# A change to a kernel

A Trainium2 kernel in Tile for eight cores. Each change is traced through the code before it is run; then its result is given, and at the end why.

## The inputs

From the reference program:

~~~python
kernel_name = 'mk_sandwich_d1_jaxref_r2_320b6b'
~~~

The reference program's inputs, by name, type and shape, before any split over the cores:

~~~text
L0_attn_x: bfloat16 [8, 1024, 512]
L0_attn_Wq: bfloat16 [512, 512]
L0_attn_bq: bfloat16 [512]
L0_attn_Wk: bfloat16 [512, 512]
L0_attn_bk: bfloat16 [512]
L0_attn_Wv: bfloat16 [512, 512]
L0_attn_bv: bfloat16 [512]
L0_attn_Wo: bfloat16 [512, 512]
L0_attn_bo: bfloat16 [512]
L0_ffn_weight: bfloat16 [512, 512]
~~~

## The kernel

This version passes the check below.

~~~python
import ml_dtypes
import numpy as np
import concourse.bass as bass
import concourse.tile as tile
from concourse import mybir
from concourse.libnrt import (
    PhysicalAddress,
    get_dma_mask_from_physical,
    logical_to_physical_core_id,
)
DT = mybir.dt
A = mybir.AluOpType
AF = mybir.ActivationFunctionType
AX = mybir.AxisListType
F32, BF, FP = DT.float32, DT.bfloat16, DT.float16
D, T, NT, NH = 512, 1024, 8, 16
EPS = 1e-5
QS = float(1.0 / np.sqrt(32.0))
MAGIC = 1536.0
SAFE = 22.0
ORDER = """
ln0 ln1 wq wk wv qk00 v0 v1 v2 v3 at000 at001 qk10 ln2 at100 at101 qk20 ln3 at200 at201 qk30 at300 at301 nm00 nm10 qk01 qk11 qk21 qk31 nm01 nm11 bd gu v4 v5 v6 v7 co br te cf t0 t1 t2 t3 at010 at011 at110 at111 at210 at211 at310 at311 t4 t5 t6 t7
"""
MODEW = 2
def input_shard_spec():
    return {"L0_attn_x": (("core_a", "core_b", "hbm"), None, None)}
def _hadamard():
    h = np.array([[1.0]])
    while h.shape[0] < D // 2:
        h = np.block([[h, h], [h, -h]])
    return h
def _bf_consts():
    ident = np.eye(128)
    had = _hadamard().reshape(2, 128, 256).transpose(1, 0, 2).reshape(128, D)
    sel = np.zeros((128, 128))
    sel[0:2, :] = 1.0
    p, q = np.arange(128)[:, None], np.arange(64)[None, :]
    m = np.where(p >= 64, (p - 64 <= q), True).astype(np.float64)
    blk = (np.arange(128)[:, None] // 32 == np.arange(32)[None, :] // 8).astype(np.float64)
    one = np.ones((128, 32))
    return np.concatenate([ident, sel, blk, one] + [m] * 8 + [had], axis=1).astype(ml_dtypes.bfloat16)
def _causal_decay():
    d = np.arange(128)[:, None] + 896 - np.arange(1920)[None, :]
    return np.where(d >= 0, -d.astype(np.float64), -60000.0).astype(np.float16)
def _f_consts():
    p = np.arange(128, dtype=np.float64)
    c = np.zeros((128, 8), np.float32)
    c[:, 0] = p - 96
    c[:, 2] = EPS
    c[:, 3] = -MAGIC
    c[:, 4] = np.log(1e-5 * np.sqrt(512.0))
    c[:, 5] = MAGIC
    return c
class Sched:
    ENG = "PADG"
    def __init__(self, rings):
        self.free = {e: 0.0 for e in self.ENG}
        self.mode = ""
        self.rings = rings
        self.rel = {t: [] for t in rings}
        self.ev = {}
        self.live = []
        self.n = 0
        self.busy = {}
        self.log = []
    def add(self, gen, prio=None):
        self.n += 1
        self.live.append([gen, next(gen), self.n if prio is None else prio])
    def _cand(self, r, prio):
        rdy = r["rdy"]
        for n in r["need"]:
            if n not in self.ev:
                return None
            rdy = max(rdy, self.ev[n])
        for t in set(r["alloc"]):
            n = r["alloc"].count(t)
            held = sum(q is None for q in self.rel[t])
            done = sorted(q for q in self.rel[t] if q is not None)
            k = len(done) - (self.rings[t] - held - n)
            if k > len(done):
                return None
            if k > 0:
                rdy = max(rdy, done[k - 1])
        best = None
        for e, c in r["eng"].items():
            if e == "P" and r["mode"] != self.mode:
                c += 0.11
            st = max(rdy, self.free[e])
            if best is None or st + c < best[2]:
                best = (st, prio + MODEW * (e == "P" and r["mode"] != self.mode), st + c, e)
        return best
    def run(self, until=None):
        while self.live:
            best = None
            for it in self.live:
                c = self._cand(it[1], it[2])
                if c and (best is None or c[:2] < best[0][:2]):
                    best = (c, it)
            assert best, [(it[2], it[1]) for it in self.live]
            (st, _, end, e), it = best
            r = it[1]
            self.free[e] = end
            self.busy[e] = self.busy.get(e, 0.0) + end - st
            self.log.append((st, end, e, it[0].__name__, it[2]))
            if e == "P":
                self.mode = r["mode"]
            hs = []
            for t in r["alloc"]:
                self.rel[t].append(None)
                hs.append((t, len(self.rel[t]) - 1))
            for t, k in r["free"]:
                self.rel[t][k] = end + LAT
            for n in r["sets"]:
                self.ev[n] = end + LAT
            try:
                it[1] = it[0].send((e, end + LAT, hs))
            except StopIteration:
                self.live.remove(it)
LAT = 0.15
def R(eng, cost=None, rdy=0.0, need=(), alloc=(), free=(), mode="f", sets=()):
    return dict(
        eng=eng if isinstance(eng, dict) else {eng: cost},
        rdy=rdy, need=list(need), alloc=list(alloc), free=list(free), mode=mode, sets=list(sets),
    )
def kernel(tc: tile.TileContext, ins: dict, outs: list) -> None:
    nc = tc.nc
    v, g_, a, pe, sp = nc.vector, nc.gpsimd, nc.scalar, nc.tensor, nc.sync
    out = outs[0]
    x = ins["L0_attn_x"][0].rearrange("(t p) d -> p t d", p=128)
    cb = nc.inline_tensor(_bf_consts(), name="cbf")
    cf = nc.inline_tensor(_f_consts(), name="cf32")
    cd = nc.inline_tensor(_causal_decay(), name="cdecay")
    with (
        tc.tile_pool(name="w", bufs=1) as w,
        tc.tile_pool(name="k", bufs=3) as k,
        tc.tile_pool(name="psm", bufs=8, space=bass.MemoryType.PSUM) as psm,
    ):
        def ps(shape, dt=F32, name="m"):
            return psm.tile(shape, dt, name=name, tag="m")
        recv = [w.tile([128, 7, D], BF, name=f"recv{t}") for t in range(NT)]
        with tc.collective(
            replica_groups=[list(range(8))], shared_outs=[r[:] for r in recv], sems=NT
        ) as cc:
            a.preload_act_table_set("natural_log_exp_and_others")
            cbt = w.tile([128, 320 + 512 + D], BF, name="cbt")
            cft = w.tile([128, 8], F32, name="cft")
            xs = [w.tile([128, 2, D], BF, name=f"x{i}", tag="xr", bufs=4) for i in range(4)]
            W = {n: k.tile([128, 4, D], BF, name="W" + n, tag="Wn", bufs=4) for n in "qkvof"}
            dram = {n: ins[f] for n, f in dict(q="L0_attn_Wq", k="L0_attn_Wk", v="L0_attn_Wv", o="L0_attn_Wo", f="L0_ffn_weight").items()}
            bcol = {n: w.tile([128, 4], BF, name="b" + n) for n in "qkv"}
            bo0 = w.tile([128, D], BF, name="bo0")
            def wload(n, eng):
                eng.dma_start(out=W[n][:], in_=dram[n].rearrange("(a p) i -> p a i", p=128))
            sp.dma_start(out=xs[0][:], in_=x[:, 0:2, :])
            a.dma_start(out=cbt[:, 0:320], in_=cb[:, 0:320])
            wload("q", sp)
            sp.dma_start(out=xs[1][:], in_=x[:, 2:4, :])
            a.dma_start(out=cft[:], in_=cf[:, :])
            for n in "qkv":
                a.dma_start(out=bcol[n][:], in_=ins["L0_attn_b" + n].rearrange("(c p) -> p c", p=128))
            wload("k", sp)
            wload("v", sp)
            sp.dma_start(out=xs[2][:], in_=x[:, 4:6, :])
            sp.dma_start(out=xs[3][:], in_=x[:, 6:8, :])
            sp.dma_start(out=cbt[:, 320:], in_=cb[:, 320:])
            wload("o", sp)
            wload("f", sp)
            g_.memset(bo0[:], 0.0)
            sp.dma_start(out=bo0[0:1, :], in_=ins["L0_attn_bo"][None, :])
            S = Sched(dict(m=8, T=8, T3=6, P=3, sq=1, u=2))
            for n, t in dict(x0=3.2, Wq=4.9, x1=5.7, Wk=7.5, Wv=9.1, x2=10.0, x3=10.8, msk=11.3, Wo=12.9, Wf=14.6).items():
                S.ev[n] = t
            S.free = dict(P=2.0, A=2.0, D=2.0, G=2.0)
            identb = cbt[:, 0:128]
            sel = cbt[:, 128:256]
            blk = cbt[:, 256:288]
            one = cbt[:, 288:289]
            msk = cbt[:, 320:832]
            had = cbt[:, 832:].rearrange("p (c d) -> p c d", c=2)
            identh = w.tile([128, 128], FP, name="identh")
            v.tensor_copy(identh[:], identb)
            bD, _, cEps, cNM, cLF, cM = (cft[:, i : i + 1] for i in range(6))
            def evac(e, out, in_):
                if e == "A":
                    a.copy(out, in_)
                else:
                    v.tensor_copy(out, in_)
            def evac_bias(e, out, in_, bias, scale=1.0):
                if e == "A":
                    a.activation(out, in_, AF.Identity, bias=bias, scale=scale)
                elif scale == 1.0:
                    v.tensor_scalar(out, in_, bias, None, A.add)
                else:
                    v.tensor_scalar(out, in_, scale, bias, A.mult, A.add)
            WT = {n: w.tile([128, 4, D], BF if n in "qkvf" else FP, name="WT" + n) for n in "qkvof"}
            def wprep(n):
                for c2 in range(2):
                    _, t, (m,) = yield R("P", 0.62, need=["W" + n], alloc="m")
                    p_ = ps([128, 2, D], BF, name="wtp")
                    for j in range(2):
                        for o in range(4):
                            pe.transpose(p_[:, j, o * 128 : o * 128 + 128], W[n][:, o, (2 * c2 + j) * 128 : (2 * c2 + j) * 128 + 128], identb)
                    e, t, _ = yield R(dict(A=0.9, D=0.6), rdy=t, free=[m], sets=[f"WT{n}{c2}"])
                    evac(e, WT[n][:, 2 * c2 : 2 * c2 + 2, :], p_[:])
            negc = w.tile([128, 2], BF, name="negc")
            g_.memset(negc[:], -1.0 / D)
            def center(n, src, need):
                t = 0.0
                sm = k.tile([128, D], FP, name="sm", tag="sm", bufs=2)
                for o in range(3):
                    _, t, _ = yield R("G", 1.15, rdy=t, need=need)
                    g_.tensor_tensor(sm[:], sm[:] if o else src[:, 0, :], src[:, o + 1, :], A.add)
                _, t, (m,) = yield R("P", 0.3, rdy=t, alloc="m")
                pm = ps([128, 4, 2])
                for c in range(4):
                    pe.matmul(pm[:, c, :], sm[:, c * 128 : c * 128 + 128], negc[:], start=True, stop=True)
                mu = k.tile([128, 4, 2], F32, name="mu", bufs=2)
                _, tm, _ = yield R("D", 0.13, rdy=t, free=[m])
                v.tensor_copy(mu[:], pm[:])
                for c in range(4):
                    _, t, (m,) = yield R("P", 0.33, alloc="m")
                    p_ = ps([128, D], BF, name="wop")
                    for o in range(4):
                        pe.transpose(p_[:, o * 128 : o * 128 + 128], src[:, o, c * 128 : c * 128 + 128], identb)
                    e, t, _ = yield R(dict(A=0.48, D=0.34), rdy=max(t, tm), free=[m], sets=[f"WT{n}{c}"])
                    evac_bias(e, WT[n][:, c, :], p_[:], mu[:, c, 0:1])
            mv = w.tile([128, NT, 2], F32, name="mv1")
            lnv = w.tile([128, NT], F32, name="lnv")
            r1 = w.tile([128, NT], F32, name="r1")
            sgx = w.tile([128, NT], F32, name="sgx")
            e1 = w.tile([128, NT], F32, name="e1")
            xn = w.tile([128, NT, D], FP, name="xn")
            xT = [w.tile([128, 4, 512], FP, name=f"xT{h}", tag="xT", bufs=2) for h in range(2)]
            def ln1(i):
                sl = slice(2 * i, 2 * i + 2)
                _, t, _ = yield R("D", 1.4, need=[f"x{i}"])
                for t_ in (2 * i, 2 * i + 1):
                    st = k.tile([128, 6], F32, name="st1")
                    v.bn_stats(st[:], xs[i][:, t_ % 2, :])
                    v.bn_aggr(mv[:, t_, :], st[:])
                _, t, _ = yield R("A", 0.35, rdy=t)
                a.activation(lnv[:, sl], mv[:, sl, 1], AF.Ln, bias=cEps)
                a.activation(r1[:, sl], lnv[:, sl], AF.Exp, scale=-0.5)
                _, t, _ = yield R("D", 0.66, rdy=t)
                for t_ in (2 * i, 2 * i + 1):
                    v.tensor_scalar(xn[:, t_, :], xs[i][:, t_ % 2, :], mv[:, t_, 0:1], r1[:, t_ : t_ + 1], A.subtract, A.mult)
                _, t, (m,) = yield R("P", 0.62, rdy=t, alloc="m")
                p_ = ps([128, 2, 4, 128], FP, name="xtp")
                for j in range(2):
                    for c in range(4):
                        pe.transpose(p_[:, j, c, :], xn[:, 2 * i + j, c * 128 : c * 128 + 128], identh[:])
                e, t, _ = yield R(dict(A=0.9, D=0.6), rdy=t, free=[m], sets=[f"xT{i}"])
                dst = xT[i // 2][:, :, (i % 2) * 256 : (i % 2) * 256 + 256].rearrange("p c (j t) -> p j c t", j=2)
                evac(e, dst, p_[:])
                yield R("A", 0.19, rdy=t, sets=[f"sgx{i}"])
                a.activation(sgx[:, sl], lnv[:, sl], AF.Exp, scale=0.5)
                yield R("G", 0.32, rdy=t, sets=[f"e1{i}"])
                g_.tensor_tensor(e1[:, sl], r1[:, sl], r1[:, sl], A.mult)
                g_.tensor_scalar(e1[:, sl], e1[:, sl], EPS, None, A.mult)
            bqs = w.tile([128, 4], F32, name="bqs")
            bkf = w.tile([128, 4], F32, name="bkf")
            QA = w.tile([128, 4, 2, 512], FP, name="QA")
            QT = [[QA[:, g, h, :] for h in range(2)] for g in range(4)]
            KA = w.tile([128, 4, 2, 576], FP, name="KA")
            KT = [[KA[:, g, h, :] for h in range(2)] for g in range(4)]
            VA = w.tile([128, NT, NH, 33], FP, name="VA")
            V1 = [VA[:, t, :, :] for t in range(NT)]
            V2 = [w.tile([128, NH, 33], FP, name=f"V2{t}") for t in range(NT)]
            for t in range(NT):
                g_.memset(V1[t][:, :, 32:33], 1.0)
            g_.memset(V2[0][0:64, :, :], 0.0)
            for g in range(4):
                g_.memset(KT[g][0][:, 0:64], 0.0)
            g_.tensor_copy(bkf[:], bcol["k"][:])
            g_.tensor_scalar(bqs[:], bcol["q"][:], QS, None, A.mult)
            def qk(g, h):
                xn_ = [f"xT{2 * h}", f"xT{2 * h + 1}"]
                _, t, (m, m2) = yield R("P", 1.06, need=xn_ + ["WTq0", "WTq1"], alloc="mm")
                q_ = ps([128, 512])
                for c in range(4):
                    pe.matmul(q_[:], WT["q"][:, c, g * 128 : g * 128 + 128], xT[h][:, c, :], start=c == 0, stop=c == 3)
                tq = t
                _, t, _ = yield R("P", 1.06, need=["WTk0", "WTk1"])
                k_ = ps([128, 512])
                for c in range(4):
                    pe.matmul(k_[:], WT["k"][:, c, g * 128 : g * 128 + 128], xT[h][:, c, :], start=c == 0, stop=c == 3)
                e, _, _ = yield R(dict(A=0.48, D=0.66), rdy=tq, free=[m], sets=[f"Q{g}{h}"])
                evac_bias(e, QT[g][h][:], q_[:], bqs[:, g : g + 1], QS)
                need = [f"K{g}0"] if h else []
                e, t, _ = yield R(dict(A=0.48, D=0.66), rdy=t, need=need, free=[m2], sets=[] if h else [f"K{g}{h}"])
                evac_bias(e, KT[g][h][:, 64:], k_[:], bkf[:, g : g + 1])
                if h == 1:
                    _, t, _ = yield R("G", 0.2, rdy=t, sets=[f"K{g}{h}"])
                    g_.tensor_copy(KT[g][1][:, 0:64], KT[g][0][:, 512:576])
            def vproj(t):
                _, t_, (m,) = yield R("P", 1.06, need=[f"xT{t // 2}", "WTv0", "WTv1"], alloc="m")
                p_ = ps([128, 512])
                for c in range(4):
                    pe.matmul(p_[:], xT[t // 4][:, c, (t % 4) * 128 : (t % 4) * 128 + 128], WT["v"][:, c, :], start=c == 0, stop=c == 3)
                e, t_, _ = yield R(dict(A=0.48, D=0.66), rdy=t_, free=[m])
                evac(e, V1[t][:, :, 0:32], p_[:].rearrange("p (h d) -> p h d", h=NH))
                S.ev[f"V{t}"] = t_ + 2.6
                sp.dma_start(out=V2[t][64:128, :, :], in_=V1[t][0:64, :, :])
                if t + 1 < NT:
                    sp.dma_start(out=V2[t + 1][0:64, :, :], in_=V1[t][64:128, :, :])
            OA = w.tile([128, NT + 4, D], FP, name="OA")
            bad = {}
            On = [OA[:, 4 * h : 4 * h + 4, :] for h in range(2)]
            def att(g, h, pr, extra=()):
                _, t, (s0, s1, pb) = yield R("P", 0.42, need=[f"Q{g}{h}", f"K{g}{h}"] + ["safe"] * h, alloc=["m", "m", "P"], mode="r")
                P = k.tile([128, 2, 8, 64], BF, name="P", bufs=3)
                s = [ps([128, 8, 64], name="s") for i in range(2)]
                for qb in range(8):
                    for i in range(2):
                        r = slice(32 * (2 * pr + i), 32 * (2 * pr + i) + 32)
                        pe.matmul(s[i][:, qb, :], KT[g][h][r, qb * 64 : qb * 64 + 128], QT[g][h][r, qb * 64 : qb * 64 + 64], start=True, stop=True)
                for i in range(2):
                    _, t, _ = yield R("A", 0.48, rdy=t, free=[s1 if i else s0])
                    a.activation(P[:, i, :, :], s[i][:], AF.Exp, bias=bD)
                e, t, _ = yield R(dict(D=0.62, G=2.2), rdy=t, need=["msk"])
                Pf = P[:].rearrange("p i m q -> p i (m q)")
                (v if e == "D" else g_).tensor_tensor(Pf, Pf, msk.unsqueeze(1).broadcast_to([128, 2, 512]), A.mult)
                _, t, (m,) = yield R("P", 0.6, rdy=t, need=[f"V{4 * h + j}" for j in range(4)], alloc="m", free=[pb], mode="c")
                o = ps([128, 4, 2, 33])
                for qb in range(8):
                    for i in range(2):
                        hd = 4 * g + 2 * pr + i
                        vv = V1 if qb % 2 else V2
                        e = qb % 2
                        pe.matmul(o[64 * e : 64 * e + 64, qb // 2, i, :], P[:, i, qb, :], vv[4 * h + qb // 2][:, hd, :], start=True, stop=True)
                _, t, _ = yield R("D", 0.45, rdy=t, free=[m], sets=[f"O{g}{h}{pr}"])
                rd = k.tile([128, 4, 2], F32, name="rd")
                v.reciprocal(rd[:], o[:, :, :, 32])
                h0 = (4 * g + 2 * pr) * 32
                dst = OA[:, bass.ds(bad["r"] * 4 + 4, 4), h0 : h0 + 64] if h else OA[:, 0:4, h0 : h0 + 64]
                dst = dst.rearrange("p t (i d) -> p t i d", i=2)
                v.tensor_tensor(dst, o[:, :, :, 0:32], rd[:].unsqueeze(3).broadcast_to([128, 4, 2, 32]), A.mult)
            nm = w.tile([128, 4], F32, name="nm")
            flag = w.tile([1, 1], DT.int32, name="flag")
            def norms(i, h):
                X = KT if i else QT
                off = 64 if i else 0
                sqs, hq = [], None
                for g in range(4):
                    _, t, hs = yield R("G", 1.15, need=[f"{'QK'[i]}{g}{h}"], alloc=[] if g else ["sq"])
                    hq = hq or hs[0]
                    sq = k.tile([128, 512], BF, name="sq", tag="sq", bufs=4)
                    src = X[g][h][:, off : off + 512]
                    g_.tensor_tensor(sq[:], src, src, A.mult)
                    sqs.append(sq)
                _, t, (m,) = yield R("P", 0.4, rdy=t, alloc="m", mode="n", free=[hq])
                p_ = ps([128, 512], name="nrm")
                for g in range(4):
                    pe.matmul(p_[32 * g : 32 * g + 32, :], blk, sqs[g][:], start=True, stop=True, tile_position=(0, 32 * g))
                _, t, _ = yield R("D", 0.6, rdy=t, free=[m], sets=[f"nm{i}{h}"])
                v.tensor_reduce(nm[:, 2 * i + h : 2 * i + h + 1], p_[:], AX.X, A.max)
            def bound():
                _, t, _ = yield R("D", 0.4, need=[f"nm{i}{h}" for i in range(2) for h in range(2)])
                c = k.tile([128, 4], F32, name="bc", bufs=1)
                ok = k.tile([128, 1], BF, name="ok", bufs=1)
                v.tensor_tensor(c[:, 0:2], nm[:, 0:4:2], nm[:, 1:4:2], A.max)
                v.tensor_tensor(c[:, 2:3], c[:, 0:1], c[:, 1:2], A.mult)
                v.tensor_scalar(ok[:], c[:, 2:3], SAFE * SAFE, None, A.is_le)
                _, t, (m,) = yield R("P", 0.15, rdy=t, alloc="m")
                p_ = ps([1, 1], name="okp")
                pe.matmul(p_[:], ok[:], one, start=True, stop=True)
                _, t, _ = yield R("D", 0.15, rdy=t, free=[m], sets=["flag"])
                v.tensor_scalar(flag[:], p_[:], 127.5, None, A.is_lt)
            def full_attention():
                tbl = k.tile([128, 1920], FP, name="tbl", tag="Wn", bufs=4)
                a.dma_start(out=tbl[:], in_=cd[:, :])
                Qf = QA[:].rearrange("p g h q -> p (g h q)")
                Kf = KA[:].rearrange("p g h q -> p (g h q)")
                Vf = VA[:].rearrange("p t h d -> p t (h d)")
                Of = OA[:].rearrange("p t d -> p (t d)")
                with tc.For_i(0, 4) as g, tc.For_i(0, NT) as t:
                    Qm = k.tile([128, 4, 128], FP, name="Qm", tag="T3", bufs=6)
                    v.memset(Qm[:], 0.0)
                    for i in range(4):
                        r = slice(32 * i, 32 * i + 32)
                        v.tensor_copy(Qm[r, i, :], Qf[r, bass.ds(g * 1024 + t * 128, 128)])
                    for i in range(4):
                        sc_ = k.tile([128, 1024], F32, name="fs", tag="Wn", bufs=4)
                        for j in range(2):
                            p_ = ps([128, 512], name="fsp")
                            pe.matmul(p_[:], Qm[:, i, :], Kf[:, bass.ds(g * 1152 + (576 * j + 64), 512)], start=True, stop=True)
                            v.tensor_tensor(sc_[:, 512 * j : 512 * j + 512], p_[:], tbl[:, bass.ds(t * -128 + (896 + 512 * j), 512)], A.add)
                        mx = k.tile([128, 4], F32, name="mx")
                        v.tensor_reduce(mx[:, 0:1], sc_[:], AX.X, A.max)
                        v.tensor_scalar(mx[:, 1:2], mx[:, 0:1], -1.0, None, A.mult)
                        P = k.tile([128, 1024], BF, name="fP", tag="P", bufs=3)
                        a.activation(P[:], sc_[:], AF.Exp, bias=mx[:, 1:2])
                        p_ = ps([128, 8, 128], BF, name="fpt")
                        for kt in range(8):
                            pe.transpose(p_[:, kt, :], P[:, kt * 128 : kt * 128 + 128], identb)
                        PT = k.tile([128, 8, 128], BF, name="fPT", tag="P", bufs=3)
                        a.copy(PT[:], p_[:])
                        o = ps([128, 33], name="fo")
                        for kt in range(8):
                            pe.matmul(o[:], PT[:, kt, :], Vf[:, kt, bass.ds(g * 132 + 33 * i, 33)], start=kt == 0, stop=kt == 7)
                        v.reciprocal(mx[:, 2:3], o[:, 32:33])
                        v.tensor_scalar(Of[:, bass.ds(t * 512 + g * 128 + 32 * i, 32)], o[:, 0:32], mx[:, 2:3], None, A.mult)
            def guard():
                need = [f"O{g}0{pr}" for g in range(4) for pr in range(2)]
                yield R("P", 0.2, need=need + ["flag"], sets=["safe"])
                for e in "PAD":
                    S.free[e] = max(S.free[e], S.ev["flag"]) + 1.8
                S.ev["safe"] = S.free["P"]
                E = mybir.EngineType
                bad["r"] = nc.values_load(flag[0:1, 0:1], engines=(E.PE, E.Activation, E.DVE, E.SP, E.Pool), min_val=0, max_val=1)
                with tc.If(bad["r"] > 0, preferred_fallthrough_block=False):
                    full_attention()
            brow = w.tile([128, D], FP, name="brow")
            def bias_row():
                _, t, hu = yield R("D", 0.4, need=["WTo3"], alloc="uu")
                bvb = k.tile([128, 4, 128], BF, name="bvb", tag="u", bufs=2)
                v.tensor_copy(bvb[:], bcol["v"][:].unsqueeze(2).broadcast_to([128, 4, 128]))
                _, t, (m,) = yield R("P", 1.32, rdy=t, need=[f"WTo{c}" for c in range(4)], alloc="m")
                p_ = ps([128, D])
                for c in range(4):
                    pe.matmul(p_[:], bvb[:, c, :], WT["o"][:, c, :], start=c == 0, stop=False)
                pe.matmul(p_[:], sel, bo0[:], start=False, stop=True)
                st = k.tile([128, 6], F32, name="stb")
                m_ = k.tile([128, 2], F32, name="mvb")
                _, t, _ = yield R("D", 2.3, rdy=t, free=[m] + hu, sets=["brow"])
                v.bn_stats(st[:], p_[:])
                v.bn_aggr(m_[:], st[:])
                full = w.tile([128, D], F32, name="bfull")
                hi = k.tile([128, D], FP, name="bhi", tag="u", bufs=2)
                v.tensor_scalar(full[:], p_[:], m_[:, 0:1], None, A.subtract)
                v.tensor_copy(hi[:], full[:])
                v.tensor_tensor(brow[:], full[:], hi[:], A.subtract)
                v.tensor_copy(brow[0:1, :], hi[0:1, :])
            tt = k.tile([128, 4, D], BF, name="tt", tag="Wn", bufs=4)
            def tern():
                sc = w.tile([128, 4], F32, name="sc")
                th = w.tile([128, 4], F32, name="th")
                nth = w.tile([128, 4], F32, name="nth")
                t = 0.0
                for o in range(4):
                    _, t, _ = yield R("D", 0.6, rdy=t, need=["Wf"])
                    v.tensor_reduce(sc[:, o : o + 1], W["f"][:, o, :], AX.X, A.add, apply_absolute_value=True)
                _, t, _ = yield R("D", 0.25, rdy=t)
                v.tensor_scalar(sc[:], sc[:], 1.0 / D, 1e-5, A.mult, A.max)
                v.tensor_scalar(th[:], sc[:], 0.5, None, A.mult)
                v.tensor_scalar(nth[:], sc[:], -0.5, None, A.mult)
                for o in range(4):
                    _, t, hu = yield R("D", 0.65, rdy=t, alloc="u")
                    u = k.tile([128, D], BF, name="u", tag="u", bufs=2)
                    v.tensor_scalar(u[:], W["f"][:, o, :], nth[:, o : o + 1], sc[:, o : o + 1], A.is_lt, A.mult)
                    v.tensor_scalar(tt[:, o, :], W["f"][:, o, :], th[:, o : o + 1], sc[:, o : o + 1], A.is_gt, A.mult)
                    _, t, _ = yield R("G", 1.15, rdy=t, sets=[f"tt{o}"], free=hu)
                    g_.tensor_tensor(tt[:, o, :], tt[:, o, :], u[:], A.subtract)
            resp = {}
            def res(t):
                if t // 2 not in resp:
                    resp[t // 2] = w.tile([128, 2, D], BF, name=f"res{t // 2}", tag="xr", bufs=4)
                return resp[t // 2][:, t % 2, :]
            def tail(ts):
                n = len(ts)
                t0 = ts[0]
                h = t0 // 4
                Rn = range(n)
                sl = slice(t0, t0 + n)
                ct = 0.31 * n
                ce = dict(A=0.07 + 0.42 * n, D=0.07 + 0.27 * n)
                def trans(src, name):
                    p_ = ps([128, n, 4, 128], FP, name=name + "p")
                    for i in Rn:
                        for c in range(4):
                            pe.transpose(p_[:, i, c, :], src(i)[:, c * 128 : c * 128 + 128], identh[:])
                    return p_, k.tile([128, n, 4, 128], FP, name=name, tag="T3", bufs=6)
                need = ["safe"] + [f"O{g}{h}{pr}" for g in range(4) for pr in range(2)]
                _, t, (m, T, q3) = yield R("P", ct, need=need, alloc=["m", "T", "T3"])
                p_, OT = trans(lambda i: On[h][:, ts[i] % 4, :], "OT")
                e, t, _ = yield R(ce, rdy=t, free=[m])
                evac(e, OT[:], p_[:])
                ss = k.tile([128, 16, n], F32, name="ss", bufs=8)
                ys, ms, ta = [], [], []
                tq = t
                for i in Rn:
                    _, t, hs = yield R("P", 1.32, rdy=tq, need=["brow"] + [f"WTo{c}" for c in range(4)], alloc=[] if i else "m" * n, free=[q3] if i == n - 1 else [])
                    ms += hs
                    y = ps([128, D], name="y")
                    pe.matmul(y[:], sel, brow[:], start=True, stop=False)
                    for c in range(4):
                        pe.matmul(y[:], OT[:, i, c, :], WT["o"][:, c, :], start=False, stop=c == 3)
                    ys.append(y)
                    _, t, _ = yield R("A", 0.58, rdy=t)
                    junk = k.tile([128, D], BF, name="junk", tag="junk", bufs=2)
                    a.activation(junk[:], y[:], AF.Square, accum_out=ss[:, 0, i : i + 1])
                _, t, _ = yield R("A", 0.35, rdy=t)
                a.activation(ss[:, 1, :], ss[:, 0, :], AF.Ln, bias=cEps, scale=1.0 / D)
                a.activation(ss[:, 2, :], ss[:, 1, :], AF.Exp, scale=-0.5)
                if ("xm", h) not in resp:
                    resp["xm", h] = w.tile([128, 4, D], FP, name=f"xm{h}", tag="xT", bufs=2)
                xm = resp["xm", h][:, t0 % 4 : t0 % 4 + n, :]
                for i in Rn:
                    _, t, _ = yield R("D", 0.68 if i else 0.8, rdy=t, free=[ms[i]])
                    if i == 0:
                        v.tensor_tensor(ss[:, 2, :], ss[:, 2, :], r1[:, sl], A.mult)
                    v.scalar_tensor_tensor(xm[:, i, :], ys[i][:], ss[:, 2, i : i + 1], xn[:, ts[i], :], A.mult, A.add)
                tx = t
                bf = k.tile([128, n, 2, D // 2], FP, name="bf", tag="bq", bufs=8)
                _, t, _ = yield R("D", 0.14 + 0.28 * n, rdy=t)
                xh_ = xm.rearrange("p n (c d) -> p n c d", c=2)
                v.tensor_tensor(bf[:, :, 0, :], xh_[:, :, 0, :], xh_[:, :, 1, :], A.add)
                v.tensor_tensor(bf[:, :, 1, :], xh_[:, :, 0, :], xh_[:, :, 1, :], A.subtract)
                _, t, (m, q3) = yield R("P", ct, rdy=t, alloc=["m", "T3"])
                p_, xmT = trans(lambda i: bf[:, i, :, :].rearrange("p c d -> p (c d)"), "xmT")
                e, tT, _ = yield R(ce, rdy=t, free=[m])
                evac(e, xmT[:], p_[:])
                for i in Rn:
                    _, t, _ = yield R("A", 0.62, rdy=tx)
                    junk2 = k.tile([128, D], BF, name="junk2", tag="junk", bufs=2)
                    a.activation(junk2[:], xm[:, i, :], AF.Square, accum_out=ss[:, 3, i : i + 1])
                _, t, _ = yield R("D", 0.12, rdy=t, need=[f"e1{j // 2}" for j in ts])
                v.scalar_tensor_tensor(ss[:, 4, :], ss[:, 3, :], 1.0 / D, e1[:, sl], A.mult, A.add)
                _, tl, _ = yield R("A", 0.35, rdy=t)
                a.activation(ss[:, 5, :], ss[:, 4, :], AF.Ln)
                a.activation(ss[:, 6, :], ss[:, 5, :], AF.Exp, bias=cLF, scale=0.5)
                _, t, sb = yield R("P", 0.56 * n, rdy=tT, alloc="m" * n, need=["msk"], free=[q3])
                xh2 = [ps([128, D], name="xh") for i in Rn]
                for i in Rn:
                    for c in range(4):
                        pe.matmul(xh2[i][:, (c // 2) * 256 : (c // 2) * 256 + 256], xmT[:, i, c, :], had[:, c % 2, :], start=c % 2 == 0, stop=c % 2 == 1)
                _, t, _ = yield R("D", 0.08 + 0.55 * n, rdy=t)
                for i in Rn:
                    v.tensor_reduce(ss[:, 7, i : i + 1], xh2[i][:], AX.X, A.max, apply_absolute_value=True)
                _, t, _ = yield R("D", 0.3, rdy=max(t - LAT, tl))
                v.tensor_tensor(ss[:, 8, :], ss[:, 7, :], ss[:, 6, :], A.max)
                v.tensor_scalar(ss[:, 8, :], ss[:, 8, :], 1.0 / 7.0, None, A.mult)
                v.reciprocal(ss[:, 9, :], ss[:, 8, :])
                qm = k.tile([128, n, D], FP, name="qm", tag="bq", bufs=8)
                for i in Rn:
                    e, t, _ = yield R(dict(D=0.66, A=0.62), rdy=t, free=[sb[i]])
                    if e == "D":
                        v.tensor_scalar(qm[:, i, :], xh2[i][:], ss[:, 9, i : i + 1], MAGIC, A.mult, A.add)
                    else:
                        a.activation(qm[:, i, :], xh2[i][:], AF.Identity, bias=cM, scale=ss[:, 9, i : i + 1])
                _, t, (m, q3) = yield R("P", ct, rdy=t, alloc=["m", "T3"])
                p_, qT = trans(lambda i: qm[:, i, :], "qT")
                _, t, _ = yield R("D", 0.07 + 0.27 * n, rdy=t, free=[m])
                v.tensor_scalar(qT[:], p_[:], -MAGIC, 7.0, A.add, A.min)
                tT = t
                yield R("D", 0.26)
                v.tensor_tensor(ss[:, 10, :], ss[:, 9, :], ss[:, 9, :], A.mult)
                v.tensor_tensor(ss[:, 11, :], ss[:, 10, :], ss[:, 4, :], A.mult)
                if ("x1", h) not in resp:
                    resp["x1", h] = k.tile([128, 4, D], FP, name=f"x1{h}", tag="Wn", bufs=4)
                x1 = resp["x1", h][:, t0 % 4 : t0 % 4 + n, :]
                f2, sb = [], []
                for i in Rn:
                    _, t, hs = yield R("P", 1.06, rdy=tT, need=[f"WTf{c}" for c in range(4)], alloc="m", free=[q3] if i == n - 1 else [])
                    sb += hs
                    f2.append(ps([128, D], name="f"))
                    for c in range(4):
                        pe.matmul(f2[i][:], qT[:, i, c, :], WT["f"][:, c, :], start=c == 0, stop=c == 3)
                    yield R("A", 0.54)
                    a.activation(x1[:, i, :], xm[:, i, :], AF.Identity, bias=mv[:, ts[i], 0:1], scale=sgx[:, ts[i] : ts[i] + 1])
                    _, t, _ = yield R("A", 0.58, rdy=t)
                    junk3 = k.tile([128, D], BF, name="junk3", tag="junk", bufs=2)
                    a.activation(junk3[:], f2[i][:], AF.Square, accum_out=ss[:, 12, i : i + 1])
                _, t, _ = yield R("D", 0.12, rdy=t)
                v.scalar_tensor_tensor(ss[:, 13, :], ss[:, 11, :], EPS * D * D, ss[:, 12, :], A.mult, A.add)
                _, t, _ = yield R("A", 0.35, rdy=t)
                a.activation(ss[:, 14, :], ss[:, 13, :], AF.Ln, scale=1.0 / D)
                a.activation(ss[:, 15, :], ss[:, 14, :], AF.Exp, scale=-0.5)
                for i in Rn:
                    _, t, _ = yield R("D", 0.68, rdy=t, free=[sb[i]] + ([T] if i == n - 1 else []))
                    v.scalar_tensor_tensor(res(ts[i]), f2[i][:], ss[:, 15, i : i + 1], x1[:, i, :], A.mult, A.add)
            gens = {}
            for i in range(4):
                gens[f"ln{i}"] = ln1(i)
            for n in "qkv":
                gens["w" + n] = wprep(n)
            for h in range(2):
                for g in range(4):
                    gens[f"qk{g}{h}"] = qk(g, h)
                    for pr in range(2):
                        gens[f"at{g}{h}{pr}"] = att(g, h, pr)
                for i in range(2):
                    gens[f"nm{i}{h}"] = norms(i, h)
            for t in range(NT):
                gens[f"v{t}"] = vproj(t)
                gens[f"t{t}"] = tail([t])
            gens["co"] = center("o", W["o"], ["Wo"])
            gens["br"] = bias_row()
            gens["te"] = tern()
            gens["cf"] = center("f", tt, [f"tt{o}" for o in range(4)])
            gens["bd"] = bound()
            gens["gu"] = guard()
            for i, n in enumerate(ORDER.split()):
                S.add(gens.pop(n), prio=i)
            assert not gens
            with tc.manual_schedule(engines={mybir.EngineType.PE, mybir.EngineType.Activation, mybir.EngineType.DVE, mybir.EngineType.Pool}):
                S.run()
            EST = max(S.free.values())
            def routes(arm):
                lg = arm.logical
                base = lg - lg % 8
                phys = [logical_to_physical_core_id(base + r, arm.node_id_4) for r in range(8)]
                return lg % 8, phys
            for arm in tc.SwitchCoreId([mybir.EngineType.Pool, mybir.EngineType.SP], n=256):
                rank, phys = routes(arm)
                if rank:
                    root = PhysicalAddress.from_phys(phys[0], node_id=arm.node_id_4)
                    mask = get_dma_mask_from_physical(phys[rank], phys[0])
                    for t in range(NT):
                        cc.remote_dma(
                            recv[t][:, rank - 1, :],
                            res(t),
                            remote_sem=cc.sems[t],
                            pid=root.pnc,
                            routing_id=root.rid,
                            dma_engine_mask=mask,
                        )
                else:
                    cc.wait_entry_barrier(synchronizes=[r[:] for r in recv])
                    inc = sum(get_dma_mask_from_physical(phys[r], phys[0]).bit_count() for r in range(1, 8))
                    for t in range(NT):
                        sp.dma_start(out=out[0, t * 128 : t * 128 + 128, :], in_=res(t))
                        cc.wait_inc(cc.sems[t], inc, acquire=[recv[t][:]])
                        sp.dma_start(
                            out=out[1:8, t * 128 : t * 128 + 128, :].rearrange("r p d -> p r d"),
                            in_=recv[t][:],
                        )
~~~

## The check

Each version is built for the chip and then run in the instruction-level simulator with its race detector on. The run must end, and the outputs must be finite and agree with the reference within bounds. A version can fail by a data race, a semaphore race, a deadlock, NaN or inf, wrong values, a read of memory that it has not written, or a refusal by the build. The simulator fills memory that was never written with NaN and refuses most reads of bytes that still belong to an earlier tile. Tile gives a tile its slot at its first write; tiles of one tag take their slots in the order in which the code first writes them, while other ready work may be reordered; a deadlock over slots is found when the kernel is built.

## Change 1, to the kernel above

~~~diff
--- before.py
+++ after.py
@@ -19,7 +19,9 @@
 MAGIC = 1536.0
 SAFE = 22.0
 ORDER = """
-ln0 ln1 wq wk wv qk00 v0 v1 v2 v3 at000 at001 qk10 ln2 at100 at101 qk20 ln3 at200 at201 qk30 at300 at301 nm00 nm10 qk01 qk11 qk21 qk31 nm01 nm11 bd gu v4 v5 v6 v7 co br te cf t0 t1 t2 t3 at010 at011 at110 at111 at210 at211 at310 at311 t4 t5 t6 t7
+ln2 qk00 qk10 nm11 t4 qk21 at000 nm00 ln3 at300 wk qk20 v5 at100 t0 bd at101 v1 at200 qk11 qk30 nm10
+at210 qk01 at311 v2 wv v0 at201 t7 v3 at011 at001 ln0 qk31 v7 at301 v6 nm01 br co at110 v4 t2 te t6
+ln1 at310 t5 at211 at111 gu at010 cf wq t1 t3
 """
 MODEW = 2
 def input_shard_spec():
@@ -367,42 +369,46 @@
                 _, t, _ = yield R("D", 0.15, rdy=t, free=[m], sets=["flag"])
                 v.tensor_scalar(flag[:], p_[:], 127.5, None, A.is_lt)
             def full_attention():
-                tbl = k.tile([128, 1920], FP, name="tbl", tag="Wn", bufs=4)
-                a.dma_start(out=tbl[:], in_=cd[:, :])
+                tbl = OA[:, NT:, :].rearrange("p t d -> p (t d)")
+                a.dma_start(out=tbl[:, 0:1920], in_=cd[:, :])
                 Qf = QA[:].rearrange("p g h q -> p (g h q)")
                 Kf = KA[:].rearrange("p g h q -> p (g h q)")
                 Vf = VA[:].rearrange("p t h d -> p t (h d)")
                 Of = OA[:].rearrange("p t d -> p (t d)")
+                sp_ = [ps([128, 512], name=f"fsp{j}") for j in range(2)]
+                pt_ = ps([128, 8, 128], BF, name="fpt")
+                o = ps([128, 33], name="fo")
+                sc_ = [w.tile([128, 512], F32, name=f"fs{j}", tag="xr", bufs=4) for j in range(2)]
+                P = k.tile([128, 1024], BF, name="fP", tag="P", bufs=3)
+                PT = k.tile([128, 8, 128], BF, name="fPT", tag="P", bufs=3)
+                Qm = k.tile([128, 4, 128], FP, name="Qm", tag="T3", bufs=6)
+                mx = k.tile([128, 4], F32, name="mx")
                 with tc.For_i(0, 4) as g, tc.For_i(0, NT) as t:
-                    Qm = k.tile([128, 4, 128], FP, name="Qm", tag="T3", bufs=6)
                     v.memset(Qm[:], 0.0)
                     for i in range(4):
                         r = slice(32 * i, 32 * i + 32)
                         v.tensor_copy(Qm[r, i, :], Qf[r, bass.ds(g * 1024 + t * 128, 128)])
                     for i in range(4):
-                        sc_ = k.tile([128, 1024], F32, name="fs", tag="Wn", bufs=4)
                         for j in range(2):
-                            p_ = ps([128, 512], name="fsp")
-                            pe.matmul(p_[:], Qm[:, i, :], Kf[:, bass.ds(g * 1152 + (576 * j + 64), 512)], start=True, stop=True)
-                            v.tensor_tensor(sc_[:, 512 * j : 512 * j + 512], p_[:], tbl[:, bass.ds(t * -128 + (896 + 512 * j), 512)], A.add)
-                        mx = k.tile([128, 4], F32, name="mx")
-                        v.tensor_reduce(mx[:, 0:1], sc_[:], AX.X, A.max)
-                        v.tensor_scalar(mx[:, 1:2], mx[:, 0:1], -1.0, None, A.mult)
-                        P = k.tile([128, 1024], BF, name="fP", tag="P", bufs=3)
-                        a.activation(P[:], sc_[:], AF.Exp, bias=mx[:, 1:2])
-                        p_ = ps([128, 8, 128], BF, name="fpt")
+                            pe.matmul(sp_[j][:], Qm[:, i, :], Kf[:, bass.ds(g * 1152 + (576 * j + 64), 512)], start=True, stop=True)
+                            v.tensor_tensor(sc_[j][:], sp_[j][:], tbl[:, bass.ds(t * -128 + (896 + 512 * j), 512)], A.add)
+                            v.tensor_reduce(mx[:, j : j + 1], sc_[j][:], AX.X, A.max)
+                        v.tensor_tensor(mx[:, 2:3], mx[:, 0:1], mx[:, 1:2], A.max)
+                        v.tensor_scalar(mx[:, 2:3], mx[:, 2:3], -1.0, None, A.mult)
+                        for j in range(2):
+                            a.activation(P[:, 512 * j : 512 * j + 512], sc_[j][:], AF.Exp, bias=mx[:, 2:3])
                         for kt in range(8):
-                            pe.transpose(p_[:, kt, :], P[:, kt * 128 : kt * 128 + 128], identb)
-                        PT = k.tile([128, 8, 128], BF, name="fPT", tag="P", bufs=3)
-                        a.copy(PT[:], p_[:])
-                        o = ps([128, 33], name="fo")
+                            pe.transpose(pt_[:, kt, :], P[:, kt * 128 : kt * 128 + 128], identb)
+                        a.copy(PT[:], pt_[:])
                         for kt in range(8):
                             pe.matmul(o[:], PT[:, kt, :], Vf[:, kt, bass.ds(g * 132 + 33 * i, 33)], start=kt == 0, stop=kt == 7)
-                        v.reciprocal(mx[:, 2:3], o[:, 32:33])
-                        v.tensor_scalar(Of[:, bass.ds(t * 512 + g * 128 + 32 * i, 32)], o[:, 0:32], mx[:, 2:3], None, A.mult)
+                        v.reciprocal(mx[:, 3:4], o[:, 32:33])
+                        v.tensor_scalar(Of[:, bass.ds(t * 512 + g * 128 + 32 * i, 32)], o[:, 0:32], mx[:, 3:4], None, A.mult)
             def guard():
                 need = [f"O{g}0{pr}" for g in range(4) for pr in range(2)]
-                yield R("P", 0.2, need=need + ["flag"], sets=["safe"])
+                _, _, hs = yield R("P", 0.2, need=need + ["flag"] + [f"V{t}" for t in range(NT)], alloc=["m"] * 4 + ["P"] * 2 + ["T3"], sets=["safe"])
+                for tag, n in hs:
+                    S.rel[tag][n] = S.free["P"]
                 for e in "PAD":
                     S.free[e] = max(S.free[e], S.ev["flag"]) + 1.8
                 S.ev["safe"] = S.free["P"]
~~~

### Trace

**1. The hunks.**
- `ORDER`: all priorities change. This touches every engine stream and the first-write order in tags `m`, `Wn`, `xr`, `xT`, `P`, `T3`, `u` and `bq`.
- `full_attention`: `tbl` becomes rows 8..11 of `OA`. Scores move from `Wn` to two `xr` tiles. Four PSUM tiles, `P`, `PT`, `Qm` and `mx` are named once, before the loops. The row maximum is taken in two halves.
- `guard`: it now needs `V0..V7`, takes 4 `m`, 2 `P` and 1 `T3`, and returns them by writing `S.rel`.

**2. Is the new list complete?** The three lines hold 22, 24 and 11 names, 57 in all. `gens` holds 4 ln, 3 w, 8 qk, 16 at, 4 nm, 8 v, 8 t and co, br, te, cf, bd, gu, which is also 57. All sixteen `at` names appear once, so `assert not gens` holds.

**3. Can `qk` take all of `m` before `wk` has run?** `qk` allocates `"mm"` needing only `xT` and `WTq`, then waits for `WTk`. Four of them would hold 8 slots, and `wk` needs one more. `run` compares `c[:2]`, so start time comes first and priority second. By hand:
- ln0 on D runs 3.2–4.6.
- wq takes P at 4.9–5.63. At 5.91 ln1 (46) beats wq (54) on D, so wq's evac goes to A at 5.78–6.68.
- wq takes P again at 5.63–6.25. ln0 takes P at 6.25–6.87, and D evacuates it by 7.91.
- wk takes P at 7.5–8.12 and its evac uses A at 8.27. Its second P is 8.12–8.74.
- ln1's normalise ends on D at 8.74, its transpose takes P at 8.89–9.51, and xT1 is ready near 10.4.

`qk00` cannot start before about 10.4, and both `wk` transposes are placed by 8.74. The hold never forms.

**4. `qk21` (5) stands before `qk20` (11).** Its K evac has `need = [f"K{g}0"] if h else []`, so it can hold one `m` while waiting. The four h=1 generators hold at most 4 this way once Q is evacuated, and an h=0 one needs 2 of 8. Progress remains possible.

**5. `Wn`.** Wq, Wk, Wv and Wo fill four slots. The Wf load waits for wq's transposes, placed by 6.25, while `te` cannot start on D before 14.6. `tt` needs another released weight, and wk is done by then. `x1` is first written after `need=[f"WTf{c}" ...]`, hence after `tt` and after `cf` has placed its reads of it. The in-order engines have no cycle here, and the guard no longer uses this tag.

**6. `xT`: `xm` overlays `xT0`/`xT1`.** Could a tail write `xm` on DVE ahead of a `vproj` evac that stands later in the stream? Every tail needs `safe`. `guard` needs `flag`, which needs all four `nm`, hence every `qk`. The added `[f"V{t}" for t in range(NT)]` requires every `vproj` to have emitted its evac. All `xT` readers therefore precede `xm`. The same need makes `VA` written before `Vf` reads it.

**7. `xr`.** `fs0` and `fs1` are 512 × 4 = 2048 B, equal to 2 × 512 × 2 for `xs`. The guard follows every `xT` event, so the last `xs` read is already emitted. The four `res` tiles come from tails, after the If. `fs` is dead by then, so four slots serve four live tiles.

**8. Guard tokens.** Can asking for 4 `m` at once starve? All `at**1` and all tails wait for `safe` at their first yield, holding nothing. The rest drain, and `O{g}0{pr}` implies that h=0 attention has returned its `P`. `for tag, n in hs: S.rel[tag][n] = S.free["P"]` returns every token, so none stays `None`. In the code there are exactly four PSUM tiles (`sp_` twice, `pt_`, `o`), two `P` tiles and one `Qm`.

**9. `tbl` inside `OA`.** `OA` has 12 rows of 512, so the view has 2048 columns and the load fills 1920. Read starts are 896−128t+512j. For t=0, j=1 they cover 1408..1919; for t=3, j=0, 512..1023; for t=7, j=0, 0..511. All were written. `Of` writes end at 7·512+3·128+96+32 = 4096, exactly where `tbl` begins. Later `at**1` writes go to rows 4..7, or to 8..11 when `bad["r"]` is 1, after the If. There is no overlap of live bytes.

**10. Loop body.** `mx` columns 0 and 1 are written by the two reduces, 2 by the max and the negation, and 3 by the reciprocal. Each is written before its read. Two half `Exp` calls with one bias equal the old full call. The new DVE max reads only SBUF, and each add has one PSUM input, within the Trainium skill's limit of one PSUM tensor input for VectorE. `pt_` is 8·128·2 = 2048 B and `sp_` 512·4 = 2048 B, one bank each.

The tiles are first written inside `For_i` though named outside. The default back edge is a full barrier, and every trip writes each before reading it. How slots are given for this form is not printed.

**11. Unmodelled tags under the shuffle.** In `bq`, each tail's `bf` is read by PE before that tail's `qm` is emitted, so eight tails keep at most eight live. `ss` has eight for eight tails. `junk` is written only by ACT and never read. For `u`, `br` takes both tokens until `hi` is consumed, so `te` cannot slip between. `T3` is held one per tail, and a tail waiting on `WTf` holds no `m`, so `cf` still gets its bank.

**12. Reads that lack a direct need.** `sgx` has no need in the tail, but `ln1` yields it before `e1`, and the tail needs `e1`. Outside `guard`, `bad["r"]` is used only in `at**1`, behind `safe`. `V2[4][0:64]` comes from v3, which the guard covers.

**13. Weighing.** No fault was followed to a failure. The riskiest places are early `m` exhaustion, closed by the start times in step 3, and `xm` over `xT`, closed by the guard's V needs. What remains open is the slot lifetime of tiles first written inside the loop. The forecast is a pass.

Verdict before the run: it passes the check (chance of passing: 76 in 100).

### Result

The version passed the check.

## Why change 1 passed

A near version deadlocked:

~~~text
concourse.bass_interp.DeadlockException: Deadlock detected!
Tile fsp_1057 (needed by I-1023, BassTileConditionalBlock from kernel.py::413) is waiting for a slot of tag 'm' of pool 'psm' (bufs=8); only 1 of that tag's slots is held (by wop_1004), but this control-flow block can't start until as many are free as its body uses.
If the tiles on a line above must be live at the same time, raise bufs= for their tag or give some of them another tag.
Core 0, ins I-1192, InstActivation from kernel.py::192 deadlocked waiting for instruction I-1023, BassTileConditionalBlock from kernel.py::413 to start in instruction I-1192
[cut]
~~~

From that version to this one:

~~~diff
--- before.py
+++ after.py
@@ -20,9 +20,9 @@
 SAFE = 22.0
 ORDER = """
-qk01 qk00 v0 nm00 at000 at110 v3 at010 at310 t5 qk11 nm10 v5 qk30 qk10 nm01 br t0 qk31 qk20 at200
-ln0 wk at300 at311 v1 ln3 at001 at101 at211 wv at201 qk21 t7 gu at210 at111 ln1 v7 at100 ln2 at301
-te wq nm11 v2 t6 t4 t3 t2 cf at011 bd v6 v4 t1 co
+ln2 qk00 qk10 nm11 t4 qk21 at000 nm00 ln3 at300 wk qk20 v5 at100 t0 bd at101 v1 at200 qk11 qk30 nm10
+at210 qk01 at311 v2 wv v0 at201 t7 v3 at011 at001 ln0 qk31 v7 at301 v6 nm01 br co at110 v4 t2 te t6
+ln1 at310 t5 at211 at111 gu at010 cf wq t1 t3
 """
-MODEW = 12
+MODEW = 2
 def input_shard_spec():
     return {"L0_attn_x": (("core_a", "core_b", "hbm"), None, None)}
@@ -370,12 +370,19 @@
                 v.tensor_scalar(flag[:], p_[:], 127.5, None, A.is_lt)
             def full_attention():
-                tbl = k.tile([128, 1920], FP, name="tbl", tag="Wn", bufs=4)
-                a.dma_start(out=tbl[:], in_=cd[:, :])
+                tbl = OA[:, NT:, :].rearrange("p t d -> p (t d)")
+                a.dma_start(out=tbl[:, 0:1920], in_=cd[:, :])
                 Qf = QA[:].rearrange("p g h q -> p (g h q)")
                 Kf = KA[:].rearrange("p g h q -> p (g h q)")
                 Vf = VA[:].rearrange("p t h d -> p t (h d)")
                 Of = OA[:].rearrange("p t d -> p (t d)")
+                sp_ = [ps([128, 512], name=f"fsp{j}") for j in range(2)]
+                pt_ = ps([128, 8, 128], BF, name="fpt")
+                o = ps([128, 33], name="fo")
+                sc_ = [w.tile([128, 512], F32, name=f"fs{j}", tag="xr", bufs=4) for j in range(2)]
+                P = k.tile([128, 1024], BF, name="fP", tag="P", bufs=3)
+                PT = k.tile([128, 8, 128], BF, name="fPT", tag="P", bufs=3)
+                Qm = k.tile([128, 4, 128], FP, name="Qm", tag="T3", bufs=6)
+                mx = k.tile([128, 4], F32, name="mx")
                 with tc.For_i(0, 4) as g, tc.For_i(0, NT) as t:
-                    Qm = k.tile([128, 4, 128], FP, name="Qm", tag="T3", bufs=6)
                     v.memset(Qm[:], 0.0)
                     for i in range(4):
@@ -383,27 +390,24 @@
                         v.tensor_copy(Qm[r, i, :], Qf[r, bass.ds(g * 1024 + t * 128, 128)])
                     for i in range(4):
-                        sc_ = k.tile([128, 1024], F32, name="fs", tag="Wn", bufs=4)
                         for j in range(2):
-                            p_ = ps([128, 512], name="fsp")
-                            pe.matmul(p_[:], Qm[:, i, :], Kf[:, bass.ds(g * 1152 + (576 * j + 64), 512)], start=True, stop=True)
-                            v.tensor_tensor(sc_[:, 512 * j : 512 * j + 512], p_[:], tbl[:, bass.ds(t * -128 + (896 + 512 * j), 512)], A.add)
-                        mx = k.tile([128, 4], F32, name="mx")
-                        v.tensor_reduce(mx[:, 0:1], sc_[:], AX.X, A.max)
-                        v.tensor_scalar(mx[:, 1:2], mx[:, 0:1], -1.0, None, A.mult)
-                        P = k.tile([128, 1024], BF, name="fP", tag="P", bufs=3)
-                        a.activation(P[:], sc_[:], AF.Exp, bias=mx[:, 1:2])
-                        p_ = ps([128, 8, 128], BF, name="fpt")
+                            pe.matmul(sp_[j][:], Qm[:, i, :], Kf[:, bass.ds(g * 1152 + (576 * j + 64), 512)], start=True, stop=True)
+                            v.tensor_tensor(sc_[j][:], sp_[j][:], tbl[:, bass.ds(t * -128 + (896 + 512 * j), 512)], A.add)
+                            v.tensor_reduce(mx[:, j : j + 1], sc_[j][:], AX.X, A.max)
+                        v.tensor_tensor(mx[:, 2:3], mx[:, 0:1], mx[:, 1:2], A.max)
+                        v.tensor_scalar(mx[:, 2:3], mx[:, 2:3], -1.0, None, A.mult)
+                        for j in range(2):
+                            a.activation(P[:, 512 * j : 512 * j + 512], sc_[j][:], AF.Exp, bias=mx[:, 2:3])
                         for kt in range(8):
-                            pe.transpose(p_[:, kt, :], P[:, kt * 128 : kt * 128 + 128], identb)
-                        PT = k.tile([128, 8, 128], BF, name="fPT", tag="P", bufs=3)
-                        a.copy(PT[:], p_[:])
-                        o = ps([128, 33], name="fo")
+                            pe.transpose(pt_[:, kt, :], P[:, kt * 128 : kt * 128 + 128], identb)
+                        a.copy(PT[:], pt_[:])
                         for kt in range(8):
                             pe.matmul(o[:], PT[:, kt, :], Vf[:, kt, bass.ds(g * 132 + 33 * i, 33)], start=kt == 0, stop=kt == 7)
-                        v.reciprocal(mx[:, 2:3], o[:, 32:33])
-                        v.tensor_scalar(Of[:, bass.ds(t * 512 + g * 128 + 32 * i, 32)], o[:, 0:32], mx[:, 2:3], None, A.mult)
+                        v.reciprocal(mx[:, 3:4], o[:, 32:33])
+                        v.tensor_scalar(Of[:, bass.ds(t * 512 + g * 128 + 32 * i, 32)], o[:, 0:32], mx[:, 3:4], None, A.mult)
             def guard():
                 need = [f"O{g}0{pr}" for g in range(4) for pr in range(2)]
-                yield R("P", 0.2, need=need + ["flag"], sets=["safe"])
+                _, _, hs = yield R("P", 0.2, need=need + ["flag"] + [f"V{t}" for t in range(NT)], alloc=["m"] * 4 + ["P"] * 2 + ["T3"], sets=["safe"])
+                for tag, n in hs:
+                    S.rel[tag][n] = S.free["P"]
                 for e in "PAD":
                     S.free[e] = max(S.free[e], S.ev["flag"]) + 1.8
~~~

The easiest place to break is the entry to `with tc.If(bad["r"] > 0, preferred_fallthrough_block=False)`. The rule comes from the near version's message: a control-flow block "can't start until as many are free as its body uses". A PSUM tile opened before the If and read after it on an in-order engine would then hold both sides, if the ring has no slot to spare for it.

In the near version each of the four `i` trips names two `fsp`, one `fpt` and one `fo`. That is 16 `m` tiles on 8 slots, so one held slot was enough to block it. `wop_1004` from `center` held one. The activation I-1192, likely its evacuation through `evac_bias`, waited for block I-1023. `guard` booked no slot, so `Sched` let `wop` straddle the block.

Here `sp_`, `pt_` and `o` are named once, four tiles in all, and `guard` takes `alloc=["m"] * 4 + ["P"] * 2 + ["T3"]`. `_cand` returns None while more than 4 of the 8 `m` are held, so the body's four `m` tiles always fit. The tokens are returned at once through `S.rel[tag][n] = S.free["P"]`. The diff also changes `ORDER` and `MODEW`, so the pass alone does not single out the smaller body and the booking; the rule in `_cand` does.

The kernel before the change has the same old body and unbooked guard. Only its `ORDER` and `MODEW = 2` differ from the near version, so its schedule was the protection.

On a chip. No chip run of this version is shown, and a pass in the simulator leaves that open.

The trace in hindsight. The forecast was right. Step 8 came closest: it matched the booking to four PSUM tiles, two `P` and one `Qm`. It asked only whether the planner would starve. It did not say that the If starts as a unit and needs those slots while an open tile's evacuation waits behind it, so the real cause was reached in part. Step 13 named early `m` exhaustion and `xm` over `xT` as riskiest instead.

Two statements in the trace are false, and neither changes the forecast. Step 1 says that all priorities change, but `at200`, `qk30` and `t2` keep places 18, 20 and 43. Steps 8, 9 and 12 write `at**1` for the attention that waits for `safe` and uses `bad["r"]`; the names are `at{g}{h}{pr}`, so the h=1 ones are `at*1*`, and `at001`, for example, has h=0 and does not wait for `safe`.

Step 10 left open how slots are given to tiles named outside the loop and first written inside it; the pass shows that this build accepts the form, but not whether the check's inputs ever enter the If.

To carry over. When priorities around a Tile `If` are shuffled, count the slots of each tag its body names and check that the planner cannot leave more tiles open across the block than the ring has to spare.
